# A change to a kernel

A Trainium2 kernel in raw Bass. Each change is traced through the code before it is run; then its result is given, and at the end why.

## The inputs

From the reference program:

~~~python
kernel_name = 'mk_decoder_postln_d2_seqx_r8_9ed643'
~~~

The reference program's inputs, by name, type and shape:

~~~text
x: float32 [4, 512, 128]
ctx_1024: float32 [4, 77, 128]
mask_BxSxS2_ik1: int32 [4, 512, 77]
L0_attn_w_in: float32 [128, 384]
L0_attn_b_in: float32 [384]
L0_attn_w_conv: float32 [384, 1, 3]
L0_attn_b_conv: float32 [384]
L0_attn_w1: float32 [3, 64]
L0_attn_b1: float32 [64]
L0_attn_w2: float32 [64, 64]
L0_attn_b2: float32 [64]
L0_attn_w3: float32 [64, 128]
L0_attn_filt_bias: float32 [128]
L0_attn_w_out: float32 [128, 128]
L0_attn_b_out: float32 [128]
L0_xattn_gamma: float32 [128]
L0_xattn_beta: float32 [128]
L0_ffn_w1: float32 [512, 128]
L0_ffn_b1: float32 [512]
L0_ffn_w2: float32 [128, 512]
L0_ffn_b2: float32 [128]
L1_attn_W_in: float32 [128, 512]
L1_attn_W_delta: float32 [256, 256]
L1_attn_b_delta: float32 [256]
L1_attn_W_B: float32 [256, 16]
L1_attn_W_C: float32 [256, 16]
L1_attn_A_log: float32 [256, 16]
L1_attn_D_param: float32 [256]
L1_attn_W_out: float32 [256, 128]
L1_xattn_Wq: float32 [128, 16, 64]
L1_xattn_Wk: float32 [128, 16, 64]
L1_xattn_Wv: float32 [128, 16, 64]
L1_xattn_Wo: float32 [16, 64, 128]
L1_xattn_bo: float32 [128]
L1_xattn_gq: float32 [64]
L1_xattn_gk: float32 [64]
L1_ffn_w_q: float32 [2048, 128]
L1_ffn_keys: float32 [8, 32, 2, 128]
L1_ffn_expert_down: float32 [1024, 128]
L1_ffn_expert_up: float32 [1024, 128]
L1_ffn_norm_w: float32 [128]
~~~

## The kernel

This version passes the check below. Parts that the changes do not touch are left out, as marked.

~~~python
from contextlib import ExitStack
import numpy as np
import concourse.bass as bass
from concourse import mybir
ALU = mybir.AluOpType
ACT = mybir.ActivationFunctionType
AX = mybir.AxisListType
F32 = mybir.dt.float32
BF16 = mybir.dt.bfloat16
I32 = mybir.dt.int32
P = 128
MASKED = -9000000000000000.0
ROUND = 12582912.0
def spread(ap, axis, n):
    dims = [list(d) for d in ap.ap]
    dims.insert(axis, [0, n])
    return bass.AP(ap.tensor, ap.offset, dims)
class Signals:
    def __init__(self, eng, step=None):
        self.eng, self.step, self.steps, self.seen = eng, step, 0, {}
    def next(self, sem, n=1):
        key = sem.name if hasattr(sem, "name") else str(sem)
        self.seen[key] = self.seen.get(key, 0) + n
        self.eng.wait_ge(sem, self.seen[key])
    def link(self, instruction):
        self.steps += 1
        instruction.then_inc(self.step, 1)
        self.eng.wait_ge(self.step, self.steps)
def decoder(nc, x, ctx_1024, mask_BxSxS2_ik1, L0_attn_w_in, L0_attn_b_in, L0_attn_w_conv,
# ... lines 30 to 36 left out
    B, S, D = x.shape
    C = ctx_1024.shape[1]
    NB = S // P
    FW = L0_attn_w2.shape[0]
    F = L0_ffn_w1.shape[0]
    FK = F // P
    DI = L1_attn_W_delta.shape[0]
    DJ = DI // P
    NS = L1_attn_W_B.shape[1]
    H, E = L1_xattn_Wq.shape[1:]
    HP = H * E // P
    PH, NK = L1_ffn_keys.shape[:2]
    NE = L1_ffn_expert_down.shape[0]
    EB = NE // P
    TOP = 8
    CANDIDATES = [(0, 1, 8), (1, 4, 4), (4, 8, 1)]
    NC = sum((i1 - i0) * nj for i0, i1, nj in CANDIDATES)
    LANES = 2
    LAG = 0
    WB = 5
    GB = 3
    POOL_LANE = 0
    PE_PAIRS = ()
    PE_HEADS = tuple(h + a for h in PE_PAIRS for a in range(2))
    ACT_HEADS = (4, 7)
    SLACK = -2.0 ** -20
    assert D == P and DJ == 2 and NE == NK * NK and 3 * 2 * NS <= P and F <= 512
    h_pad = nc.dram_tensor("h_pad", (3 * P,), F32, kind="Internal").ap()
    with ExitStack() as ctx:
        def sb(name, shape, dt=F32):
            return ctx.enter_context(nc.sbuf_tensor(name, shape, dt))
        def sem(name):
            return ctx.enter_context(nc.semaphore(name))
        def lanes(make, name, *a):
            return [make(f"{name}{s}", *a) for s in range(LANES)]
        PS = [ctx.enter_context(nc.psum_tensor(f"ps{s}", [P, 4, 512], F32)) for s in range(LANES)]
        ident = sb("ident", [P, P])
        ident_bf = sb("ident_bf", [P, P], BF16)
        ones = sb("ones", [P, P])
        pair_pick = sb("pair_pick", [P, HP, H])
        minus_half = sb("minus_half", [P, 64])
        row_pick = sb("row_pick", [96, 2 * NS, P], BF16)
        key_pick = sb("key_pick", [P, NK, NK])
        w_in = sb("w_in", [P, 2, P])
        conv_w = sb("conv_w", [P, 3, 3])
        conv_b = sb("conv_b", [P, 3])
        in_b = sb("in_b", [P, 3])
        f_w1 = sb("f_w1", [3, FW])
        f_b1 = sb("f_b1", [FW, 1])
# ... lines 86 to 130 left out
        X = lanes(sb, "x", [P, NB, P])
        R = lanes(sb, "r", [P, NB, P])
        R2 = lanes(sb, "r2", [P, NB, P])
        XT = lanes(sb, "xT", [P, S])
        CT = lanes(sb, "c", [C, P])
        CTT = lanes(sb, "cT", [P, C])
        MK = lanes(sb, "mask", [P, NB, C], I32)
        BNS = lanes(sb, "bns", [P, NB, 6])
        MV = lanes(sb, "mv", [P, NB, 2])
        VE = lanes(sb, "ve", [P, 64])
        RS = lanes(sb, "rs", [P, 64])
        ST = lanes(sb, "st", [P, 6, NB])
        WORDS = 14300
        mem = lanes(sb, "mem", [P, WORDS])
        def carve(arena, sizes):
            at, pieces = 0, {}
            for name, (rows, shape, dt) in sizes.items():
                n = int(np.prod(shape))
                words = n if dt is not BF16 else n // 2
                piece = arena[0:rows, at:at + words]
                if dt is BF16:
                    piece = piece.bitcast(BF16)
                if len(shape) > 1:
                    axes = "abcd"[:len(shape)]
                    piece = piece.rearrange(f"p ({' '.join(axes)}) -> p {' '.join(axes)}",
                                            **dict(zip(axes[1:], shape[1:])))
                pieces[name] = piece
                at += words
            assert at <= arena.shape[1], (at, arena.shape)
            return pieces
        def per_lane(**sizes):
            made = [carve(mem[s], sizes) for s in range(LANES)]
            return [[m[name] for m in made] for name in sizes]
# ... lines 164 to 167 left out
        _, LG, LE, PT = per_lane(
# ... lines 169 to 177 left out
        _, CSB = per_lane(front=(P, (7 * DJ * S + S // 2,), F32), csb=(P, (S,), F32))
        _, dA = per_lane(front=(P, (3 * DJ * S,), F32), da=(P, (2, DJ, S), F32))
        AT, SC, MX, RD = per_lane(
            at=(C, (2, 2, S), F32), sc=(P, (GB, 2, NB, C), F32), mx=(P, (2, NB), F32), rd=(P, (GB, 2, NB), F32))
        squares_end = HP * S + S
        assert squares_end >= 4 * S + GB * (2 * NB * C + 2 * NB) + 2 * NB
        _, AQ, KT, VW = per_lane(
            front=(P, (squares_end,), F32), aq=(P, (HP, S), F32), kt=(P, (HP, C), F32), vw=(C, (H, P), F32))
        KN, KQ = per_lane(kn=(C, (H, E), F32), kq=(C, (H, E), F32))
        QSQ, = per_lane(qsq=(P, (HP, S), F32))
        _, SSQ = per_lane(front=(P, (HP * S,), F32), ssq=(H, (S,), F32))
        SIM, OS, SUMS, T8, TT, TH, WH, GT, HWT, SIMT = per_lane(
            sim=(P, (NB, 2 * PH * NK), F32), os=(P, (NB, P), F32), sums=(P, (PH, NC), F32),
            t8=(P, (2, PH, TOP), F32), tt=(P, (PH, TOP), F32), th=(P, (PH,), F32),
            wh=(P, (WB, NE), F32), gt=(P, (EB, S), F32), hwT=(P, (EB, P), F32),
            simT=(P, (2, PH // 2, P), F32))
        prep = carve(mem[0], dict(q1_w=(P, (FK, P), F32), q2_w=(P, (F,), F32), q_t=(P, (F,), F32),
                                  p_q=(P, (2 * PH, P), F32), p_keys=(P, (2, 2, P), F32),
                                  p_keysT=(P, (4, P), F32), p_down=(P, (EB, P), F32), a_v=(P, (H * E,), F32),
                                  a_vT=(P, (HP, P), F32), a_o=(P, (HP, P), F32),
                                  q1_n=(P, (FK, P), BF16), q2_n=(P, (F,), BF16),
                                  taps=(P, (2 * P,), F32)))
# ... lines 200 to 220 left out
        def column(ap):
            return ap.rearrange("(p o) -> p o", o=1)
        def row(ap):
            return ap.rearrange("(o p) -> o p", o=1)
        def down(ap, n=P):
            return bass.AP(ap.tensor, ap.offset, [[0, n], *[list(d) for d in ap.ap]])
# ... lines 227 to 272 left out
        ALL_LOADED = 16 * len(loads)
        ALL_LATE = 16 * len(late_loads)
        with nc.Block() as block:
            @block.sync
            def _(sp):
                with nc.allow_non_contiguous_dma("small vectors down the partitions"):
                    for to, of in loads[0::2]:
                        sp.dma_start(to, of).then_inc(p_load, 16)
                    for to, of in late_loads:
                        sp.dma_start(to, of).then_inc(p_late, 16)
                sp.wait_ge(p_hrow, 1)
                sp.dma_start(row(h_pad), f_row[:]).then_inc(p_toe, 16)
                sp.wait_ge(p_toe, 16)
                sp.dma_start(taps[:], bass.AP(h_pad.tensor, 0, [[1, P], [1, 2 * P]])).then_inc(p_toe, 16)
            @block.gpsimd
            def _(pool):
                w = Signals(pool, p_step_pool)
                w.link(nc.gpsimd.memset(minus_half[:], -0.5))
                w.link(nc.gpsimd.memset(ones[:], 1.0))
                w.link(nc.gpsimd.memset(ident[:], 0.0))
                w.link(nc.gpsimd.affine_select(out=ident[:], in_=ident[:], compare_op=ALU.not_equal,
                                               fill=1.0, base=0, pattern=[[-1, P]], channel_multiplier=1))
                w.link(nc.gpsimd.memset(row_pick[:], 0.0))
                for g in range(3):
                    w.link(nc.gpsimd.affine_select(
                        out=row_pick[:], in_=row_pick[:], compare_op=ALU.not_equal, fill=1.0,
                        base=-2 * NS * g, pattern=[[-1, 2 * NS], [0, P]], channel_multiplier=1))
                w.link(nc.gpsimd.memset(key_pick[:], 0.0))
                for q in range(4):
                    w.link(nc.gpsimd.affine_select(
                        out=key_pick[:], in_=key_pick[:], compare_op=ALU.not_equal, fill=1.0, base=-q * NK,
                        pattern=([[0, NK], [-1, NK]] if q % 2 else [[-1, NK], [0, NK]]), channel_multiplier=1))
                w.link(nc.gpsimd.memset(pair_pick[:], 0.0))
                for j in range(HP):
                    nc.gpsimd.memset(pair_pick[0:E, j, 2 * j:2 * j + 1], 1.0)
                    nc.gpsimd.memset(pair_pick[E:2 * E, j, 2 * j + 1:2 * j + 2], 1.0)
                w.link(nc.gpsimd.memset(f_t[:], 0.0))
                for s in range(LANES):
                    w.link(nc.gpsimd.memset(VE[s][:], 1.0))
                nc.gpsimd.memset(f_row[:], 0.0).then_inc(p_const, 1)
            @block.tensor
            def _(pe):
                w = Signals(pe)
                pe.wait_ge(p_load, ALL_LOADED)
                pe.wait_ge(p_const, 1)
                pe.matmul(PS[0][0:FW, 0, 0:1], f_w1[:], f_t[:], start=True, stop=True).then_inc(p_pe, 1)
                pe.wait_ge(p_dve, 1)
                pe.matmul(PS[0][0:FW, 0, 1:2], f_w2[:], f_h1[:], start=True, stop=True).then_inc(p_pe, 1)
                pe.wait_ge(p_dve, 2)
                pe.matmul(PS[0][0:1, 0, 128:256], f_h2[:], f_w3[:, :], start=True, stop=True).then_inc(p_pe, 1)
                pe.wait_ge(p_dve, 3)
                pe.matmul(PS[0][:, 1, 0:2], ones[:], q_abs[:], start=True, stop=True).then_inc(p_pe, 1)
                for n in range(4):
                    mm = pe.transpose(PS[0][:, 2, n * P:(n + 1) * P], p_keys[:, n // 2, n % 2, :], ident[:])
# ... lines 327 to 357 left out
            @block.scalar
            def _(act):
                w = Signals(act, p_step_act)
                with nc.allow_non_contiguous_dma("small vectors down the partitions"):
                    for to, of in loads[1::2]:
                        act.dma_start(to, of).then_inc(p_load, 16)
                act.wait_ge(p_load, ALL_LOADED)
                act.wait_ge(p_const, 1)
                for n in range(2):
                    act.wait_ge(p_step_dve, n + 1)
                    nc.scalar.activation(f_e[:], f_z[:], ACT.Tanh, scale=0.5).then_inc(p_act, 1)
                w.link(nc.scalar.activation(f_decay[:], fb_row[:], ACT.Abs))
                nc.scalar.activation(f_decay[:], f_decay[:], ACT.Exp, scale=-0.0).then_inc(p_act, 1)
                nc.scalar.activation(m_aexp[:], m_alog[:], ACT.Exp).then_inc(p_act, 1)
                act.wait_ge(p_pe, 5)
                nc.scalar.activation(p_keysT[:].rearrange("p a b -> p (a b)"), PS[0][:, 2, :], ACT.Copy)\
                    .then_inc(p_act, 1)
                act.wait_ge(p_pe, 6)
                nc.scalar.activation(p_downT[:].rearrange("p (a b) -> p a b", a=2), PS[1][:, 0:2, :], ACT.Copy)\
                    .then_inc(p_act, 1)
                act.wait_ge(p_pe, 7)
                nc.scalar.activation(p_m[:], PS[0][:, 3, :], ACT.Copy)
                act.wait_ge(p_pe, 8)
                nc.scalar.activation(q1T[:], PS[1][:, 2, :].bitcast(BF16)[:, 0:F], ACT.Copy)
                nc.scalar.activation(q2T[:].rearrange("p a b -> p (a b)"),
                                     PS[1][:, 3, :].bitcast(BF16)[:, 0:F], ACT.Copy).then_inc(p_act, 1)
                act.wait_ge(p_pe, 9)
                nc.scalar.activation(a_vT[:].rearrange("p (a b) c -> p a (b c)", a=2), PS[1][:, 0:2, :], ACT.Copy)\
                    .then_inc(p_act, 1)
                act.wait_ge(p_pe, 10)
                for a in range(2):
                    for b in range(2):
                        nc.scalar.activation(a_vo[:, 8 * b:8 * b + 8, :].rearrange("p (j a) d -> p a j d", a=2)[:, a],
                                             PS[a][:, 2 + b, :].rearrange("p (j d) -> p j d", d=P), ACT.Copy)
            @block.vector
            def _(dve):
                w = Signals(dve, p_step_dve)
                dve.wait_ge(p_load, ALL_LOADED)
                dve.wait_ge(p_const, 1)
                for n, (b, h) in enumerate([(f_b1, f_h1), (f_b2, f_h2)]):
                    dve.wait_ge(p_pe, n + 1)
                    w.link(nc.vector.tensor_tensor(f_z[:], PS[0][0:FW, 0, n:n + 1], b[:], ALU.add))
                    dve.wait_ge(p_act, n + 1)
                    nc.vector.scalar_tensor_tensor(out=h[:], in0=f_e[:], scalar=1.0, in1=f_z[:],
                                                   op0=ALU.add, op1=ALU.mult)
                    dve.drain()
                    nc.vector.tensor_scalar(h[:], h[:], 0.5, None, ALU.mult).then_inc(p_dve, 1)
                nc.vector.tensor_copy(ident_bf[:], ident[:])
                nc.vector.tensor_reduce(q_abs[:, 0:1], q1_w[:].rearrange("p a b -> p (a b)"), AX.X, ALU.add,
                                        apply_absolute_value=True)
                nc.vector.tensor_reduce(q_abs[:, 1:2], q2_w[:], AX.X, ALU.add,
                                        apply_absolute_value=True).then_inc(p_dve, 1)
                dve.wait_ge(p_pe, 3)
                dve.wait_ge(p_act, 3)
                nc.vector.tensor_tensor(f_row[:, P:2 * P], PS[0][0:1, 0, 128:256][:, ::-1],
                                        f_decay[:, ::-1], ALU.mult).then_inc(p_hrow, 1)
                dve.wait_ge(p_pe, 4)
                w.link(nc.vector.tensor_scalar(q_clip[:], PS[0][:, 1, 0:2], 1.0 / (F * D), 1e-5,
                                               ALU.mult, ALU.max))
                w.link(nc.vector.reciprocal(q_scale[:], q_clip[:]))
                nc.vector.tensor_scalar(q_deq[:], q_clip[:], 1.0 / 127.0, None, ALU.mult)
                for k, (of, to) in enumerate([(q1_w[:].rearrange("p a b -> p (a b)"),
                                               q1_n[:].rearrange("p a b -> p (a b)")), (q2_w[:], q2_n[:])]):
                    w.link(nc.vector.tensor_scalar(q_t[:], of, q_scale[:, k:k + 1], ROUND, ALU.mult, ALU.add))
                    w.link(nc.vector.tensor_scalar(q_t[:], q_t[:], -ROUND, 1.0, ALU.add, ALU.min))
                    last = nc.vector.tensor_scalar(to, q_t[:], -1.0, None, ALU.max)
                    if k == 0:
                        w.link(last)
                last.then_inc(p_dve, 1)
                w.link(nc.vector.tensor_tensor(a_g[:], a_gq[:], a_gk[:], ALU.mult))
                w.link(nc.vector.tensor_scalar(a_g[:], a_g[:], float(E) ** -0.5, None, ALU.mult))
                dve.wait_ge(p_act, 4)
                nc.vector.tensor_scalar(m_A[:], m_aexp[:], -1.0, None, ALU.mult)
                dve.wait_ge(p_toe, 32)
                nc.vector.tensor_copy(toe[:], taps[:, ::-1])
        ring_order = [(3, "keys", 0, 0)]
        for k in range(NB):
            ring_order += [(8.8 + 20 * k + h + 0.01 * (2 * half + a), "sum", k, 2 * (h + a) + half)
                           for h in PE_PAIRS for half in range(2) for a in range(2)]
            if k == 0:
                ring_order += [(10.65 + e, "in", k, e) for e in range(EB)]
            else:
                ring_order += [(9.9 + 20 * k, "out", k - 1, 0)]
            if k + 1 < NB:
                ring_order += [(17.7 + 20 * k, "keys", k + 1, 0)]
        ring_order = sorted(ring_order) + [(90, "out", NB - 1, 0)]
        RING = {entry[1:]: n for n, entry in enumerate(ring_order)}
        def ring_bank(n):
            return 2 + n % 2
        def in_turn(program):
            runs = [program(s) for s in range(LANES)]
            stage = [next(r) for r in runs]
            while any(n is not None for n in stage):
                s = min((n + LAG * s, s) for s, n in enumerate(stage) if n is not None)[1]
                stage[s] = next(runs[s], None)
        def merged(*runs):
            stage = [next(r, None) for r in runs]
            while any(n is not None for n in stage):
                n, i = min((n, i) for i, n in enumerate(stage) if n is not None)
                yield n
                stage[i] = next(runs[i], None)
        def sublayers(phases):
            def program(s):
                for n, phase in enumerate(phases):
                    for stage in phase(s):
                        yield 100 * n + stage
            return program
# ... lines 465 to 487 left out
        def pe_program(block):
            @block.tensor
            def _(pe):
                w = Signals(pe)
                def G(n, s):
                    return sg[n][s]
                def turn(s, of, bank):
                    for k in range(NB):
                        mm = pe.transpose(PS[s][:, bank, k * P:(k + 1) * P], of[:, k, :], ident[:])
                    mm.then_inc(G("turned", s), 1)
                def hyena(s):
# ... lines 499 to 502 left out
                    pe.wait_ge(G("ctx_loaded", s), 16)
                    pe.transpose(ps[:, 3, 0:C], CT[s][:], ident[0:C, 0:C]).then_inc(G("turned", s), 1)
                    yield 1
                    w.next(G("xT_ready", s))
# ... lines 507 to 601 left out
                    def broadcast(row_n, bank, ready):
                        pe.matmul(ps[:, bank, :], row_pick[:, row_n, :], BCS[s][:], start=True, stop=True)\
                            .then_inc(G(ready, s), 1)
# ... lines 605 to 632 left out
                def cross1(s):
# ... lines 634 to 637 left out
                    for j in range(2):
                        pe.matmul(ps[0:C, 1 + j, :], CTT[s][:], a_k[:, j * 512:(j + 1) * 512],
                                  start=True, stop=True).then_inc(G("k_ready", s), 1)
                    def values(n):
                        pe.matmul(ps[0:C, (3, 0)[n % 2], :], CTT[s][:],
                                  a_vo[:, 4 * n:4 * n + 4, :].rearrange("p h d -> p (h d)"), start=True, stop=True)\
                            .then_inc(G("v_ready", s), 1)
# ... lines 645 to 659 left out
                    def squares(j):
                        w.next(G("qsq_ready", s))
                        return pe.matmul(ps[0:H, 3, :], pair_pick[:, j, :], QSQ[s][:, j, :],
                                         start=(j == 0), stop=(j == HP - 1))
# ... lines 664 to 684 left out
                    def scores(j):
                        if j >= 1:
                            w.next(G("s_drained", s))
                        for k in range(NB):
                            for a in range(2):
                                mm = pe.matmul(ps[:, a, k * C:(k + 1) * C],
                                               AQ[s][a * E:(a + 1) * E, j, k * P:(k + 1) * P],
                                               KT[s][a * E:(a + 1) * E, j, :], start=True, stop=True)
                        mm.then_inc(G("s_ready", s), 1)
                    def weights_turned(j, a):
                        if a == 0:
                            w.next(G("pn_ready", s))
                        if j or a:
                            w.next(G("wT_ready", s))
                        for k in range(NB):
                            mm = pe.transpose(ps[0:C, 2, k * P:(k + 1) * P], SC[s][:, j % GB, a, k, :], ident[:])
                        mm.then_inc(G("turned", s), 1)
                    def attended(j, a):
                        return pe.matmul(ps[:, 3, :], VW[s][:, 2 * j + a, :], AT[s][:, j % 2, a, :],
                                         start=(j == 0 and a == 0), stop=(j == HP - 1 and a == 1))
# ... lines 705 to 729 left out
                def experts(s):
# ... lines 731 to 737 left out
                    for k in range(NB):
                        pe.matmul(ps[:, k, :], XT[s][:, k * P:(k + 1) * P], p_m[:], start=True, stop=True)\
                            .then_inc(G("sim_ready", s), 1)
                    def ring(*entry):
                        n = RING[entry]
                        if n >= 2:
                            pe.wait_ge(G("ring_free", s), n - 1)
                        return ring_bank(n)
                    def keys_turned(k):
                        b = ring("keys", k, 0)
                        for q in range(PH // 2):
                            mm = pe.transpose(ps[:, b, q * P:(q + 1) * P], SIM[s][:, k, q * P:(q + 1) * P], ident[:])
                        mm.then_inc(G("ring_full", s), 1)
                    def key_sums(k, h, half):
                        rows = slice(h % 2 * 2 * NK, (h % 2 + 1) * 2 * NK)
                        pe.wait_ge(G("ring_free", s), RING["keys", k, 0] + 1)
                        pe.matmul(ps[:, ring("sum", k, 2 * h + half), :], SIMT[s][rows, k % 2, h // 2, :],
                                  key_pick[rows, half * (NK // 2):(half + 1) * (NK // 2), :]
                                  .rearrange("p i j -> p (i j)"), start=True, stop=True)\
                            .then_inc(G("ring_full", s), 1)
                    def expert_inputs(e):
                        pe.matmul(ps[:, ring("in", 0, e), :], p_downT[:, e * P:(e + 1) * P], XT[s][:], start=True, stop=True)\
                            .then_inc(G("ring_full", s), 1)
                    def outputs(k):
                        w.next(G("hw_ready", s))
                        b = ring("out", k, 0)
                        for e in range(EB):
                            mm = pe.matmul(ps[:, b, 0:P], HWT[s][:, e, :], p_up[:, e, :],
                                           start=(e == 0), stop=(e == EB - 1))
                        mm.then_inc(G("ring_full", s), 1)
                    def sums():
                        for k in range(NB):
                            for h in PE_PAIRS:
                                for half in range(2):
                                    for a in range(2):
                                        yield 8.8 + 20 * k + h + 0.01 * (2 * half + a)
                                        key_sums(k, h + a, half)
                    def others():
                        for e in range(EB):
                            yield 10.65 + e
                            expert_inputs(e)
                        for k in range(NB):
                            if k + 1 < NB:
                                yield 17.7 + 20 * k
                                keys_turned(k + 1)
                            yield 9.9 + 20 * (k + 1)
                            outputs(k)
                    def weights():
                        for k in range(NB):
                            for h in range(PH):
                                yield 10.6 + 20 * k + h
                                w.next(G("wh_ready", s))
                                if h == 0 and k >= 1:
                                    pe.wait_ge(G("hw_ready", s), k)
                                for e in range(EB):
                                    mm = pe.matmul(ps[:, e // 4, (e % 4) * P:(e % 4 + 1) * P],
                                                   WH[s][:, (k * PH + h) % WB, e * P:(e + 1) * P], ident[:],
                                                   start=(h == 0 and e % 4 == 0), stop=(h == PH - 1 and e % 4 == 3),
                                                   is_transpose=True, skip_group_check=True)
                                mm.then_inc(G("wh_used", s), 1)
                    yield 3
                    w.next(G("sim_sb", s), NB)
                    keys_turned(0)
                    yield from merged(sums(), others(), weights())
                in_turn(sublayers([hyena, cross0, bitffn, scan, cross1, experts]))
        def act_program(block):
            @block.scalar
            def _(act):
                w = Signals(act, act_step)
                def G(n, s):
                    return sg[n][s]
                def copy(to, of, signal=None, **kw):
                    ins = nc.scalar.activation(to, of, ACT.Copy, **kw)
                    if signal is not None:
                        ins.then_inc(signal, 1)
                    return ins
                def turned(s, to, of, ready, **kw):
                    w.next(G("turned", s))
                    copy(to, of, G(ready, s), **kw)
# ... lines 817 to 831 left out
                def cross0(s):
                    ps = PS[s]
                    yield 0
                    turned(s, XT[s][:], ps[:, 0, :], "xT_ready")
                    yield 1
                    w.next(G("l_ready", s))
                    nc.scalar.activation(LE[s][:], LG[s][:], ACT.Exp).then_inc(G("p_ready", s), 1)
                    yield 2
                    turned(s, PT[s][:], ps[0:C, 2, :], "pT_ready")
# ... lines 841 to 854 left out
                def scan(s):
                    ps = PS[s]
                    act.wait_ge(p_late, ALL_LATE)
                    yield 0
                    turned(s, XT[s][:], ps[:, 0, :], "xT_ready")
# ... lines 860 to 918 left out
                    def exponentials(j):
                        w.next(G("l_ready", s))
                        nc.scalar.activation(SC[s][:, j % GB].rearrange("p a b c -> p (a b c)"),
                                             SC[s][:, j % GB].rearrange("p a b c -> p (a b c)"), ACT.Exp)\
                            .then_inc(G("p_ready", s), 1)
# ... lines 924 to 935 left out
                def experts(s):
# ... lines 937 to 940 left out
                    for k in range(NB):
                        w.next(G("sim_ready", s))
                        copy(SIM[s][:, k, :], ps[:, k, :], G("sim_sb", s))
                    def ring(*entry):
                        n = RING[entry]
                        act.wait_ge(G("ring_full", s), n + 1)
                        return ps[:, ring_bank(n), :]
                    def keys_turned(k):
                        of = ring("keys", k, 0)
                        nc.scalar.activation(SIMT[s][:, k % 2].rearrange("p a b -> p (a b)"), of, ACT.Copy)\
                            .then_inc(G("ring_free", s), 1)
                    def key_sums(k, h, half):
                        n = k * PH + h
                        if n >= WB:
                            act.wait_ge(G("wh_used", s), n - WB + 1)
                        of = ring("sum", k, 2 * h + half)
                        copy(WH[s][:, n % WB, half * (NE // 2):(half + 1) * (NE // 2)], of, G("ring_free", s))
                    def own_sums():
                        for k in range(NB):
                            sims = SIM[s][:, k, :].rearrange("p (h a n) -> p a h n", a=2, h=PH)
                            for h in ACT_HEADS:
                                n = k * PH + h
                                for quarter in range(4):
                                    yield 6.5 + 20 * k + h + 0.9 * quarter
                                    if n >= WB and quarter == 0:
                                        act.wait_ge(G("wh_used", s), n - WB + 1)
                                    for i in range(quarter * NK // 4, (quarter + 1) * NK // 4):
                                        ins = nc.scalar.activation(WH[s][:, n % WB, i * NK:(i + 1) * NK],
                                                                   sims[:, 1, h, :], ACT.Identity,
                                                                   bias=sims[:, 0, h, i:i + 1])
                                ins.then_inc(G("asum_ready", s), 1)
                    def expert_inputs(e):
                        of = ring("in", 0, e)
                        nc.scalar.activation(GT[s][:, e, :], of, ACT.Gelu).then_inc(G("ring_free", s), 1)
                    def outputs(k):
                        of = ring("out", k, 0)
                        copy(OS[s][:, k, :], of[:, 0:P], G("ring_free", s))
                    def sums():
                        for k in range(NB):
                            for h in PE_PAIRS:
                                for half in range(2):
                                    for a in range(2):
                                        yield 8.8 + 20 * k + h + 0.01 * (2 * half + a)
                                        key_sums(k, h + a, half)
                    def others():
                        for e in range(EB):
                            yield 10.65 + e
                            expert_inputs(e)
                        for k in range(NB):
                            if k + 1 < NB:
                                yield 17.7 + 20 * k
                                keys_turned(k + 1)
                            yield 9.9 + 20 * (k + 1)
                            outputs(k)
                    yield 3
                    keys_turned(0)
                    yield from merged(sums(), others(), own_sums())
                in_turn(sublayers([hyena, cross0, bitffn, scan, cross1, experts]))
        def dve_program(block):
            @block.vector
            def _(dve):
                w = Signals(dve, dve_step)
                def G(n, s):
                    return sg[n][s]
                def statistics(s, of, eps):
                    for k in range(NB):
                        ins = nc.vector.bn_stats(BNS[s][:, k, :], of[:, k, :])
                    w.link(ins)
                    for k in range(NB):
                        ins = nc.vector.bn_aggr(MV[s][:, k, :], BNS[s][:, k, :])
                    w.link(ins)
                    nc.vector.tensor_scalar(VE[s][:, 0:NB], MV[s][:, :, 1], eps, None, ALU.add)\
                        .then_inc(G("var_ready", s), 1)
                def normalised(s, of, to):
                    w.next(G("rstd_ready", s))
                    for k in range(NB):
                        ins = nc.vector.tensor_scalar(to[:, k, :], of[:, k, :], MV[s][:, k, 0:1],
                                                      RS[s][:, k:k + 1], ALU.subtract, ALU.mult)
                    return ins
                def residual(s, of, bias):
                    w.link(nc.vector.tensor_tensor(R[s][:], of, X[s][:], ALU.add))
                    if bias is not None:
                        w.link(nc.vector.tensor_tensor(R[s][:], R[s][:], spread(bias[:], 1, NB), ALU.add))
                    statistics(s, R[s], 1e-5)
                def new_x(s):
                    normalised(s, R[s], X[s]).then_inc(G("x_ready", s), 1)
                    w.next(G("x_ready", s))
                def bank(s, n):
                    return PS[s][:, n, :].rearrange("p (k d) -> p k d", k=NB)
                def hyena(s):
                    ps = PS[s]
                    yield 1
                    dve.wait_ge(G("x_loaded", s), 16)
                    for j, c in enumerate((0, 2)):
                        w.next(G("conv0", s))
# ... lines 1036 to 1043 left out
                    w.next(G("v1_ready", s))
                    dve.wait_ge(G("mask_loaded", s), 16)
                    nc.vector.tensor_scalar(PEN[s][:], MK[s][:], 0, MASKED, ALU.is_equal, ALU.mult)
                    yield 3
# ... lines 1048 to 1052 left out
                    yield 4
                    dve.wait_ge(p_late, ALL_LATE)
                    w.next(G("o_ready", s))
                    residual(s, bank(s, 1), b_out)
# ... lines 1057 to 1082 left out
                def mean_squares(s, source, n):
                    nc.vector.tensor_scalar(VE[s][:, 0:NB], source, 1.0 / n, 1e-6, ALU.mult, ALU.add)\
                        .then_inc(G("var_ready", s), 1)
                def quantise_scales(s, deq):
                    w.next(G("rstd_ready", s))
                    w.link(nc.vector.tensor_tensor(ST[s][:, 1, :], ST[s][:, 0, :], RS[s][:, 0:NB], ALU.mult))
                    w.link(nc.vector.tensor_scalar(ST[s][:, 1, :], ST[s][:, 1, :], 1e-5, None, ALU.max))
                    w.link(nc.vector.reciprocal(ST[s][:, 3, :], ST[s][:, 1, :]))
                    nc.vector.tensor_scalar(ST[s][:, 5, :], ST[s][:, 1, :], deq, None, ALU.mult)
                    w.link(nc.vector.tensor_scalar(ST[s][:, 3, :], ST[s][:, 3, :], 127.0, None, ALU.mult))
# ... lines 1093 to 1131 left out
                def scan(s):
# ... lines 1133 to 1158 left out
                    for j in range(DJ):
                        nc.vector.tensor_scalar(DL[s][:, j, :], ps[:, 1 + j, :], m_bdelta[:, j:j + 1], 0.0,
                                                ALU.add, ALU.max).then_inc(G("own_done", s), 1)
                    yield 2.5
                    w.next(G("own_done", s), DJ)
# ... lines 1164 to 1206 left out
                def cross1(s):
# ... lines 1208 to 1230 left out
                    def logits(j):
                        raw = ps[:, 0:2, 0:NB * C].rearrange("p a (k c) -> p a k c", c=C)
                        to = SC[s][:, j % GB]
                        w.next(G("s_ready", s))
                        nc.vector.tensor_reduce(MX[s][:], raw, AX.X, ALU.max).then_inc(G("own_done", s), 1)
                        yield 0.1
                        w.next(G("own_done", s))
# ... lines 1238 to 1247 left out
                    def probabilities(j):
                        p, rd = SC[s][:, j % GB], RD[s][:, j % GB]
                        w.next(G("p_ready", s))
                        nc.vector.tensor_reduce(rd, p, AX.X, ALU.add).then_inc(G("own_done", s), 1)
                        yield 0.1
                        w.next(G("own_done", s))
                        nc.vector.reciprocal(rd, rd).then_inc(G("own_done", s), 1)
                        yield 0.2
                        w.next(G("own_done", s))
                        nc.vector.tensor_tensor(p, p, spread(rd, 3, C), ALU.mult).then_inc(G("pn_ready", s), 1)
                    def staged(stage, steps):
                        yield stage
                        for n in steps:
                            yield stage + n
# ... lines 1262 to 1271 left out
                def experts(s):
# ... lines 1273 to 1282 left out
                    def weighted(k):
                        dve.wait_ge(G("wh_used", s), (k + 1) * PH)
                        if k >= 1:
                            dve.wait_ge(G("ring_free", s), RING["out", k - 1, 0] + 1)
                        else:
                            dve.wait_ge(G("ring_free", s), RING["in", 0, EB - 1] + 1)
                        nc.vector.tensor_tensor(
                            HWT[s], ps[:, 0:2, :].rearrange("p a (b c) -> p (a b) c", c=P),
                            GT[s][:, :, k * P:(k + 1) * P], ALU.mult).then_inc(G("hw_ready", s), 1)
                    def best_keys(k):
                        w.next(G("sim_sb", s))
                        sims = SIM[s][:, k, :].rearrange("p (h a n) -> p a h n", a=2, h=PH)
                        for a in range(2):
                            for h in range(PH):
                                ins = nc.vector.max(T8[s][:, a, h, :], sims[:, a, h, :])
                        ins.then_inc(G("own_done", s), 1)
                    def thresholds(k):
                        w.next(G("own_done", s))
                        c = 0
                        for i0, i1, nj in CANDIDATES:
                            n = (i1 - i0) * nj
                            ins = nc.vector.tensor_tensor(
                                SUMS[s][:, :, c:c + n].rearrange("p h (i j) -> p h i j", j=nj),
                                spread(T8[s][:, 0, :, i0:i1], 3, nj), spread(T8[s][:, 1, :, 0:nj], 2, i1 - i0),
                                ALU.add)
                            c += n
                        w.link(ins)
                        nc.vector.tensor_reduce(TH[s][:], T8[s][:].rearrange("p a h r -> p h a r"), AX.XY, ALU.max,
                                                apply_absolute_value=True)
                        for h in range(PH):
                            ins = nc.vector.max(TT[s][:, h, :], SUMS[s][:, h, :])
                        w.link(ins)
                        w.link(nc.vector.scalar_tensor_tensor(out=TH[s][:], in0=TH[s][:], scalar=SLACK,
                                                              in1=TT[s][:, :, TOP - 1], op0=ALU.mult, op1=ALU.add))
                        w.link(nc.vector.tensor_scalar(TH[s][:], TH[s][:], 0.0, None, ALU.max))
                    def sums():
                        for k in range(NB):
                            sims = SIM[s][:, k, :].rearrange("p (h a n) -> p a h n", a=2, h=PH)
                            for h in range(PH):
                                if h not in PE_HEADS and h not in ACT_HEADS:
                                    n = k * PH + h
                                    yield (17.95 + 20 * (k - 1) if h == 0 and k >= 1 else 10 + 20 * k + h)
                                    if n >= WB:
                                        dve.wait_ge(G("wh_used", s), n - WB + 1)
                                    nc.vector.tensor_tensor(
                                        WH[s][:, n % WB, :].rearrange("p (i j) -> p i j", i=NK),
                                        spread(sims[:, 0, h, :], 2, NK), spread(sims[:, 1, h, :], 1, NK), ALU.add)\
                                        .then_inc(G("own_done", s), 1)
                    def weights():
                        for k in range(NB):
                            for h in range(PH):
                                wh = WH[s][:, (k * PH + h) % WB, :]
                                yield 10.5 + 20 * k + h
                                if h in PE_HEADS:
                                    dve.wait_ge(G("ring_free", s), RING["sum", k, 2 * h + 1] + 1)
                                elif h in ACT_HEADS:
                                    w.next(G("asum_ready", s))
                                else:
                                    w.next(G("own_done", s))
                                nc.vector.scalar_tensor_tensor(
                                    out=wh, in0=wh, scalar=TH[s][:, h:h + 1], in1=wh,
                                    op0=ALU.is_ge, op1=ALU.mult).then_inc(G("wh_ready", s), 1)
                            if k + 1 < NB:
                                yield 17.9 + 20 * k
                                best_keys(k + 1)
                                yield 17.92 + 20 * k
                                thresholds(k + 1)
                            yield 18 + 20 * k
                            weighted(k)
# ... lines 1352 to 1356 left out
                    yield 94
                    dve.wait_ge(G("ring_free", s), RING["out", NB - 1, 0] + 1)
                    residual(s, OS[s][:], None)
                    yield 95
                    new_x(s)
                in_turn(sublayers([hyena, cross0, bitffn, scan, cross1, experts]))
        def pool_program(block):
            @block.gpsimd
            def _(pool):
                w = Signals(pool)
                def rsqrt(s, rows, n, i=0):
                    if i == 0:
                        w.next(sg["var_ready"][s])
                    nc.gpsimd.tensor_tensor(RS[s][0:rows, i * n:(i + 1) * n], VE[s][0:rows, i * n:(i + 1) * n],
                                            minus_half[0:rows, 0:n], ALU.pow)\
                        .then_inc(sg["rstd_ready"][s], 1)
# ... lines 1373 to 1402 left out
_INS = ['x', 'ctx_1024', 'mask_BxSxS2_ik1', 'L0_attn_w_in', 'L0_attn_b_in', 'L0_attn_w_conv',
# ... lines 1404 to 1410 left out
def kernel(**inputs):
# ... lines 1412 to 1417 left out
    for name in _INS:
        a = _np.ascontiguousarray(inputs[name])
        arrays[f"in_{name}_dram"] = a
        args.append(nc.dram_tensor(f"in_{name}_dram", a.shape, _mybir.dt.from_np(a.dtype), kind="ExternalInput").ap())
    args.append(nc.dram_tensor("out_0_dram", inputs["x"].shape, F32, kind="ExternalOutput").ap())
# ... lines 1423 to 1426 left out
~~~

## The check

Each version is built for the chip and then run in the instruction-level simulator with its race detector on. The run must end, and the outputs must be finite and agree with the reference within bounds. A version can fail by a data race, a semaphore race, a deadlock, NaN or inf, wrong values, a read of memory that it has not written, or a refusal by the build. The simulator fills memory that was never written with NaN and refuses most reads of bytes that still belong to an earlier tile.

## Change 1, to the kernel above

~~~diff
--- before.py
+++ after.py
@@ -56,10 +56,7 @@
     WB = 5
     GB = 3
     POOL_LANE = 0
-    PE_PAIRS = ()
-    PE_HEADS = tuple(h + a for h in PE_PAIRS for a in range(2))
     ACT_HEADS = (4, 7)
-    SLACK = -2.0 ** -20
     assert D == P and DJ == 2 and NE == NK * NK and 3 * 2 * NS <= P and F <= 512
     h_pad = nc.dram_tensor("h_pad", (3 * P,), F32, kind="Internal").ap()
     with ExitStack() as ctx:
@@ -76,7 +73,6 @@
         pair_pick = sb("pair_pick", [P, HP, H])
         minus_half = sb("minus_half", [P, 64])
         row_pick = sb("row_pick", [96, 2 * NS, P], BF16)
-        key_pick = sb("key_pick", [P, NK, NK])
         w_in = sb("w_in", [P, 2, P])
         conv_w = sb("conv_w", [P, 3, 3])
         conv_b = sb("conv_b", [P, 3])
@@ -186,11 +182,10 @@
         KN, KQ = per_lane(kn=(C, (H, E), F32), kq=(C, (H, E), F32))
         QSQ, = per_lane(qsq=(P, (HP, S), F32))
         _, SSQ = per_lane(front=(P, (HP * S,), F32), ssq=(H, (S,), F32))
-        SIM, OS, SUMS, T8, TT, TH, WH, GT, HWT, SIMT = per_lane(
+        SIM, OS, SUMS, T8, TT, TH, WH, GT, HWT = per_lane(
             sim=(P, (NB, 2 * PH * NK), F32), os=(P, (NB, P), F32), sums=(P, (PH, NC), F32),
             t8=(P, (2, PH, TOP), F32), tt=(P, (PH, TOP), F32), th=(P, (PH,), F32),
-            wh=(P, (WB, NE), F32), gt=(P, (EB, S), F32), hwT=(P, (EB, P), F32),
-            simT=(P, (2, PH // 2, P), F32))
+            wh=(P, (WB, NE), F32), gt=(P, (EB, S), F32), hwT=(P, (EB, P), F32))
         prep = carve(mem[0], dict(q1_w=(P, (FK, P), F32), q2_w=(P, (F,), F32), q_t=(P, (F,), F32),
                                   p_q=(P, (2 * PH, P), F32), p_keys=(P, (2, 2, P), F32),
                                   p_keysT=(P, (4, P), F32), p_down=(P, (EB, P), F32), a_v=(P, (H * E,), F32),
@@ -297,11 +292,6 @@
                     w.link(nc.gpsimd.affine_select(
                         out=row_pick[:], in_=row_pick[:], compare_op=ALU.not_equal, fill=1.0,
                         base=-2 * NS * g, pattern=[[-1, 2 * NS], [0, P]], channel_multiplier=1))
-                w.link(nc.gpsimd.memset(key_pick[:], 0.0))
-                for q in range(4):
-                    w.link(nc.gpsimd.affine_select(
-                        out=key_pick[:], in_=key_pick[:], compare_op=ALU.not_equal, fill=1.0, base=-q * NK,
-                        pattern=([[0, NK], [-1, NK]] if q % 2 else [[-1, NK], [0, NK]]), channel_multiplier=1))
                 w.link(nc.gpsimd.memset(pair_pick[:], 0.0))
                 for j in range(HP):
                     nc.gpsimd.memset(pair_pick[0:E, j, 2 * j:2 * j + 1], 1.0)
@@ -430,16 +420,12 @@
                 nc.vector.tensor_scalar(m_A[:], m_aexp[:], -1.0, None, ALU.mult)
                 dve.wait_ge(p_toe, 32)
                 nc.vector.tensor_copy(toe[:], taps[:, ::-1])
-        ring_order = [(3, "keys", 0, 0)]
+        ring_order = []
         for k in range(NB):
-            ring_order += [(8.8 + 20 * k + h + 0.01 * (2 * half + a), "sum", k, 2 * (h + a) + half)
-                           for h in PE_PAIRS for half in range(2) for a in range(2)]
             if k == 0:
                 ring_order += [(10.65 + e, "in", k, e) for e in range(EB)]
             else:
                 ring_order += [(9.9 + 20 * k, "out", k - 1, 0)]
-            if k + 1 < NB:
-                ring_order += [(17.7 + 20 * k, "keys", k + 1, 0)]
         ring_order = sorted(ring_order) + [(90, "out", NB - 1, 0)]
         RING = {entry[1:]: n for n, entry in enumerate(ring_order)}
         def ring_bank(n):
@@ -743,18 +729,6 @@
                         if n >= 2:
                             pe.wait_ge(G("ring_free", s), n - 1)
                         return ring_bank(n)
-                    def keys_turned(k):
-                        b = ring("keys", k, 0)
-                        for q in range(PH // 2):
-                            mm = pe.transpose(ps[:, b, q * P:(q + 1) * P], SIM[s][:, k, q * P:(q + 1) * P], ident[:])
-                        mm.then_inc(G("ring_full", s), 1)
-                    def key_sums(k, h, half):
-                        rows = slice(h % 2 * 2 * NK, (h % 2 + 1) * 2 * NK)
-                        pe.wait_ge(G("ring_free", s), RING["keys", k, 0] + 1)
-                        pe.matmul(ps[:, ring("sum", k, 2 * h + half), :], SIMT[s][rows, k % 2, h // 2, :],
-                                  key_pick[rows, half * (NK // 2):(half + 1) * (NK // 2), :]
-                                  .rearrange("p i j -> p (i j)"), start=True, stop=True)\
-                            .then_inc(G("ring_full", s), 1)
                     def expert_inputs(e):
                         pe.matmul(ps[:, ring("in", 0, e), :], p_downT[:, e * P:(e + 1) * P], XT[s][:], start=True, stop=True)\
                             .then_inc(G("ring_full", s), 1)
@@ -765,21 +739,11 @@
                             mm = pe.matmul(ps[:, b, 0:P], HWT[s][:, e, :], p_up[:, e, :],
                                            start=(e == 0), stop=(e == EB - 1))
                         mm.then_inc(G("ring_full", s), 1)
-                    def sums():
-                        for k in range(NB):
-                            for h in PE_PAIRS:
-                                for half in range(2):
-                                    for a in range(2):
-                                        yield 8.8 + 20 * k + h + 0.01 * (2 * half + a)
-                                        key_sums(k, h + a, half)
                     def others():
                         for e in range(EB):
                             yield 10.65 + e
                             expert_inputs(e)
                         for k in range(NB):
-                            if k + 1 < NB:
-                                yield 17.7 + 20 * k
-                                keys_turned(k + 1)
                             yield 9.9 + 20 * (k + 1)
                             outputs(k)
                     def weights():
@@ -797,8 +761,7 @@
                                 mm.then_inc(G("wh_used", s), 1)
                     yield 3
                     w.next(G("sim_sb", s), NB)
-                    keys_turned(0)
-                    yield from merged(sums(), others(), weights())
+                    yield from merged(others(), weights())
                 in_turn(sublayers([hyena, cross0, bitffn, scan, cross1, experts]))
         def act_program(block):
             @block.scalar
@@ -945,16 +908,6 @@
                         n = RING[entry]
                         act.wait_ge(G("ring_full", s), n + 1)
                         return ps[:, ring_bank(n), :]
-                    def keys_turned(k):
-                        of = ring("keys", k, 0)
-                        nc.scalar.activation(SIMT[s][:, k % 2].rearrange("p a b -> p (a b)"), of, ACT.Copy)\
-                            .then_inc(G("ring_free", s), 1)
-                    def key_sums(k, h, half):
-                        n = k * PH + h
-                        if n >= WB:
-                            act.wait_ge(G("wh_used", s), n - WB + 1)
-                        of = ring("sum", k, 2 * h + half)
-                        copy(WH[s][:, n % WB, half * (NE // 2):(half + 1) * (NE // 2)], of, G("ring_free", s))
                     def own_sums():
                         for k in range(NB):
                             sims = SIM[s][:, k, :].rearrange("p (h a n) -> p a h n", a=2, h=PH)
@@ -975,26 +928,15 @@
                     def outputs(k):
                         of = ring("out", k, 0)
                         copy(OS[s][:, k, :], of[:, 0:P], G("ring_free", s))
-                    def sums():
-                        for k in range(NB):
-                            for h in PE_PAIRS:
-                                for half in range(2):
-                                    for a in range(2):
-                                        yield 8.8 + 20 * k + h + 0.01 * (2 * half + a)
-                                        key_sums(k, h + a, half)
                     def others():
                         for e in range(EB):
                             yield 10.65 + e
                             expert_inputs(e)
                         for k in range(NB):
-                            if k + 1 < NB:
-                                yield 17.7 + 20 * k
-                                keys_turned(k + 1)
                             yield 9.9 + 20 * (k + 1)
                             outputs(k)
                     yield 3
-                    keys_turned(0)
-                    yield from merged(sums(), others(), own_sums())
+                    yield from merged(others(), own_sums())
                 in_turn(sublayers([hyena, cross0, bitffn, scan, cross1, experts]))
         def dve_program(block):
             @block.vector
@@ -1307,19 +1249,15 @@
                                 ALU.add)
                             c += n
                         w.link(ins)
-                        nc.vector.tensor_reduce(TH[s][:], T8[s][:].rearrange("p a h r -> p h a r"), AX.XY, ALU.max,
-                                                apply_absolute_value=True)
                         for h in range(PH):
                             ins = nc.vector.max(TT[s][:, h, :], SUMS[s][:, h, :])
                         w.link(ins)
-                        w.link(nc.vector.scalar_tensor_tensor(out=TH[s][:], in0=TH[s][:], scalar=SLACK,
-                                                              in1=TT[s][:, :, TOP - 1], op0=ALU.mult, op1=ALU.add))
-                        w.link(nc.vector.tensor_scalar(TH[s][:], TH[s][:], 0.0, None, ALU.max))
+                        w.link(nc.vector.tensor_scalar(TH[s][:], TT[s][:, :, TOP - 1], 0.0, None, ALU.max))
                     def sums():
                         for k in range(NB):
                             sims = SIM[s][:, k, :].rearrange("p (h a n) -> p a h n", a=2, h=PH)
                             for h in range(PH):
-                                if h not in PE_HEADS and h not in ACT_HEADS:
+                                if h not in ACT_HEADS:
                                     n = k * PH + h
                                     yield (17.95 + 20 * (k - 1) if h == 0 and k >= 1 else 10 + 20 * k + h)
                                     if n >= WB:
@@ -1333,9 +1271,7 @@
                             for h in range(PH):
                                 wh = WH[s][:, (k * PH + h) % WB, :]
                                 yield 10.5 + 20 * k + h
-                                if h in PE_HEADS:
-                                    dve.wait_ge(G("ring_free", s), RING["sum", k, 2 * h + 1] + 1)
-                                elif h in ACT_HEADS:
+                                if h in ACT_HEADS:
                                     w.next(G("asum_ready", s))
                                 else:
                                     w.next(G("own_done", s))
~~~

### Trace

1. Hunks in order.
 - Constants: `PE_PAIRS`, `PE_HEADS`, `SLACK` go. Tile `key_pick` goes.
 - `per_lane`: `simT` goes, the last piece of the arena.
 - Pool setup: the `key_pick` memset and four selects go, each with its link.
 - `ring_order`: entries "keys" and "sum" go, so indices and bank parity shift.
 - PE: `keys_turned`, `key_sums`, `sums` go, with the call at stage 3.
 - ACT: the same three go, with the `keys_turned(0)` call after `yield 3`.
 - DVE `thresholds`: the absolute maximum and the SLACK step go, and TH comes straight from TT. The `PE_HEADS` branches go.

2. Sizes. `ps[:, 0, :]` fills XT with S columns and `ps` banks hold 512, so S = 512 and NB = 4. `weighted` views two banks as EB blocks of 128, so EB = 8, NE = 1024, NK = 32. SIM row k is `2 * PH * NK` in one bank, giving PH = 8. `PE_PAIRS` was empty, so `sums()` and `key_sums` emitted nothing, and `key_pick` had no reader but `key_sums`. `keys_turned`, however, did run.

3. Arena. `simT` stood after `hwT`, so no other offset in this carve moves. `pair_pick`'s memset is still linked ahead of its small memsets, and the final `p_const` increment stays. No space grows.

4. Ring. Old: keys0 = 0, in e = e+1, keys1 = 9, out0 = 10 and so on. New: in 0..7 = 0..7, out0 = 8, out1 = 9, out2 = 10, out3 = 11. Both PE and ACT read indices from `RING`. PE emits in 10.65..17.65, then 29.9, 49.9, 69.9, 89.9, the same order as the table. PE in 0 now takes bank 2 and in 1 bank 3, neither waiting on `ring_free`. Might they overwrite SIM's source banks before ACT has copied them? `w.next(G("sim_sb", s), NB)` stays at PE stage 3, so all four copies are complete. In 2 waits `ring_free >= 1`, the Gelu of in 0 on bank 2. Out0 (n = 8, bank 2) waits 7, which covers in 6. The last, out3 (n = 11, bank 3), waits 10, which covers out1. Banks are safe.

5. DVE counts. `weighted(0)` waits `RING["in", 0, 7] + 1` = 8, so all GT blocks exist. `weighted(1)` waits 9, so PE has consumed HWT for out0. `weighted(3)` waits 11. The end waits 12, equal to the total of `ring_free` increments (8 + 4). These agree.

6. Deadlock? ACT at 10.5 writes n = 4 with no wait (4 < 5). At 13.5, n = 7 waits `wh_used >= 3`, given by PE at 12.6, whose prior ring entries are in 0 and in 1; ACT drained those at 10.65 and 11.65. For k = 1, h = 4 at 30.5, n = 12 waits 8, all of row block 0. PE at 30.6 waits `hw_ready >= 1`, produced by DVE at stage 18. The last block has the same shape. No cycle is found in the printed lines.

7. Thresholds. Does the exact comparison lose a selected entry? The candidate sums are fp32 adds of T8 values. WH is an fp32 add on DVE for most heads, and on ACT heads it is `ACT.Identity` with scale 1 and bias. The Trainium skill's ScalarE page gives scale and bias as one fused multiply-add with a single rounding, so x·1 + b equals the fp32 add. SLACK mattered only for sums made by PE. The `max(..., 0.0)` clamp remains. `w.link(ins)` after SUMS and after the TT maxima still orders the reads, and TH is linked before use. TH's previous readers come before those links. Shapes are `[P, PH]` on both sides. This closes by arithmetic.

8. Waits lost with the removed blocks. On ACT, `keys_turned(0)` began with `ring("keys", 0, 0)`, that is `act.wait_ge(G("ring_full", s), 1)`. PE raised that only after `w.next(G("sim_sb", s), NB)`, which counts completion of ACT's own four copies `copy(SIM[s][:, k, :], ps[:, k, :], G("sim_sb", s))`. So the wait proved to ACT that its SIM writes had landed.

9. Who reads SIM on ACT afterwards? `own_sums` reads `sims[:, 1, h, :]` and takes `bias=sims[:, 0, h, i:i + 1]` from SIM. Its first stage is 6.5 + 4 = 10.5. `merged` picks the lower of 10.65 (`expert_inputs(0)`, which waits `ring_full >= 1`) and 10.5, so `own_sums` goes first. Its only wait is `if n >= WB and quarter == 0`; n = 4 and WB = 5, so it is skipped.

10. Does lane interleaving supply another wait? `in_turn` runs lane 0 from 3 to 10.5 and lane 1 from 3 to 10.5, with nothing emitted, then lane 0's eight Identity instructions, then lane 1's or the 10.65 stage. Before that, ACT waited only on `sim_ready` of each lane. PE raises `sim_ready` from four matmuls into four separate banks with no wait on `sim_sb` between them, so it says nothing of ACT's copies. Lines 937 to 940 stand before the copies and cannot order their completion.

11. Is queue order enough on ACT? ScalarE's queue is strict FIFO, but that is issue order. The Trainium skill's VectorE page states that a same-engine read after write without a semaphore is unsafe, naming also a ScalarE accumulator output used as the next op's `scale`. Here several copies may lie between writer and reader (seven for lane 0, fewer for lane 1's first row), so stale data on silicon is less likely. The race detector needs an ordering edge, though. The printed code supplies one for each such pair elsewhere: `w.link` around Abs and Exp on ACT, and `w.next(G("own_done", s))` on DVE even across a yield. For k = 0, h = 4 none remains.

12. Later reads. Quarter 1 at 11.4 follows `expert_inputs(0)` at 10.65, whose `ring_full >= 1` follows PE's `sim_sb` wait; it and every k >= 1 read are ordered. Only quarter 0 of head 4, block 0, in each lane is exposed. DVE's `best_keys` keeps its own `sim_sb` wait.

13. Weighing. Ring indices, banks, thresholds and progress hold. One fault remains, present in the emitted order on every schedule: ACT writes SIM block 0 and then reads it for WH slot 4 with no wait joining them. The forecast is a data race report at the first Identity of `own_sums`. The doubt is whether the detector counts ACT's queue order with copies in between as an ordering.

Verdict before the run: it fails with a data race (chance of passing: 17 in 100).

### Result

The version failed with a data race.

~~~text
RaceCondition: Single-core race (core 0)
READ(mem0) without proper synchronization with prior op WRITE(mem0) which is Activation instruction #258, but this READ is only synchronized with Activation instructions through #257.
Prior Instruction I-2474 : ACT Activation wait:S[sim_ready0]>=1 out=[dt.float32@mem0_set:[[14300, 128], [1, 512]]] in=[dt.float32@ps0_set:[[2048, 128], [1, 512]], 0, 1, 0] func=ActivationFunctionType.Copy  update:S[sim_sb0]++1
Current Instruction I-2489 : ACT Activation out=[dt.float32@mem0_set+7048:[[14300, 128], [1, 32]]] in=[dt.float32@mem0_set+288:[[14300, 128], [1, 32]], dt.float32@mem0_set+256:[[14300, 128], [1, 1]], 1, 0] func=ActivationFunctionType.Identity 
~~~

## Trying a fix

Steps 8 to 12 found this. I-2474 is lane 0's `copy` for k = 0; I-2489 reads `mem0` words 288 and 256, head 4's halves, into word 7048, WH slot 4. The cure to try is ACT's own `sim_sb` wait in each lane, once, before `own_sums`.

~~~diff
--- before.py
+++ after.py
@@ -937,4 +937,5 @@
                             outputs(k)
                     yield 3
+                    w.next(G("sim_sb", s), NB)
                     yield from merged(others(), own_sums())
                 in_turn(sublayers([hyena, cross0, bitffn, scan, cross1, experts]))
~~~

The new wait counts all NB completed copies in each lane before any Identity reads SIM. The printed code gives `sim_sb` no later increment, so the wait adds no uncounted one, and it needs only copies already issued ahead of it, so it cannot close a cycle. Ring banks, arena and thresholds stay as traced. The remaining risk is a second fault behind the race, such as a selection differing at the exact threshold; it looks small. Chance of passing: 91 in 100.

The patched version passed the check.

The run confirms that the race is gone and that no later fault stops the version in the simulator; it was not run on a chip. The patch cures the fault. Counting NB copies is more than block 0's read needs, but the deleted wait rested on the same count. Both lanes' waits precede lane 0's first Identity. No run tested lane 1's wait alone.

## Why change 1 failed

The rule that decides the case comes from the message: an earlier place in ACT's own program is not an ordering for a read after a write, so the write's completion must be established before the read, by a wait or by a drain such as the `dve.drain()` that the setup uses on DVE. Before the change, ACT's `ring_full` wait in `keys_turned(0)` supplied it through PE.

Harm on a chip is unclear. The Trainium skill's VectorE page calls a same-engine read after write unsafe on consecutive ops, and says that one intervening DVE op removed it. Here the copies for k = 1 to 3 intervene on ScalarE.

The trace in hindsight. The verdict before the run was right, and for the right cause. Steps 8 and 9 decided it, and both hold. The failing run settles the doubt of step 13: the detector does not take ACT's queue order, with copies in between, as an ordering. Step 11's "seven for lane 0" agrees with the printed order, since both lanes pass stage 3 before either runs 10.5. The patched version keeps the new ring indices and the plain threshold, which supports steps 4, 5 and 7 in the simulator. The failing run stopped at lane 0; the added line stands in each lane's program, so it covers the same exposure in lane 1.

To carry over. When a dead stage is removed from one engine's program, check whether its wait on another engine also proved, through that engine, that this engine's own earlier writes had completed. Then check each read of those writes for a remaining wait that still proves it.
